# Moving the GpSimd waits on evacuated convolution tiles one block earlier in the FIR mixing loop of weights_fir

A Trainium2 kernel in raw Bass, reviewed for correctness before it was run.

## The reference

~~~python
import numpy as np
import jax
import jax.numpy as jnp
def _softmax(x, axis=-1):
    return jax.nn.softmax(x, axis=axis)
def _gelu(x):
    return jax.nn.gelu(x, approximate=True)
def _silu(x):
    return jax.nn.silu(x)
def _sigmoid(x):
    return jax.nn.sigmoid(x)
def _layernorm(x, axis=-1, eps=1e-05):
    m = jnp.mean(x, axis=axis, keepdims=True)
    v = jnp.var(x, axis=axis, keepdims=True)
    return (x - m) / jnp.sqrt(v + eps)
def _scatter_add(tgt, idx, src, axis=0):
    return tgt.at[idx].add(src)
def _segment_sum(src, seg, n):
    return jax.ops.segment_sum(src, seg, n)
kernel_name = 'mk_seq_postln_d1_jaxref_r4_667b9b'
def setup_inputs(seed: int=0):
    np.random.seed(seed)
    _w = jnp.asarray
    def _L0_attn_setup():
        import jax, jax.numpy as jnp
        import numpy as np
        from jax.scipy.linalg import solve_triangular
        B, L, D, H = (1, 512, 256, 4)
        DK = DV = D // H
        CONV = 4
        FIR_S, FIR_M, FIR_L = (3, 15, 63)
        CHUNK = 32
        def _l2norm(x):
            return x * jax.lax.rsqrt(jnp.sum(x * x, -1, keepdims=True) + 1e-06)
        def _short_conv(x, w):
            K = w.shape[-1]
            l = x.shape[1]
            xp = jnp.pad(x, ((0, 0), (K - 1, 0), (0, 0)))
            y = sum((xp[:, j:j + l, :] * w[:, j] for j in range(K)))
            return jax.nn.silu(y)
        def _fir(x, filt):
            b, l, h, d = x.shape
            K = filt.shape[-1]
            xf = jnp.transpose(x.reshape(b, l, h * d), (0, 2, 1))
            y = jax.lax.conv_general_dilated(xf, filt.reshape(h * d, 1, K), (1,), [(K - 1, 0)], feature_group_count=h * d)
            return jnp.transpose(y, (0, 2, 1)).reshape(b, l, h, d)
        def _delta_rule_chunkwise(q, k, v, beta):
            b, h, Lq, dk = q.shape
            c = CHUNK
            n = Lq // c
            q = _l2norm(q)
            k = _l2norm(k)
            v = v * beta[..., None]
            kb = k * beta[..., None]
            rs = lambda t: t.reshape(b, h, n, c, t.shape[-1])
            qc, kc, vc, kbc = (rs(q), rs(k), rs(v), rs(kb))
            tri_strict = jnp.tril(jnp.ones((c, c), bool), -1)
            A = jnp.where(tri_strict, -(kbc @ jnp.swapaxes(kc, -1, -2)), 0.0)
            eye = jnp.eye(c, dtype=q.dtype)
            M = eye - A
            T = solve_triangular(M, jnp.broadcast_to(eye, M.shape), lower=True)
            u = T @ vc
            w = T @ kbc
            causal = jnp.tril(jnp.ones((c, c), bool))
            def step(S, inp):
                q_i, k_i, u_i, w_i = inp
                attn = jnp.where(causal, q_i @ jnp.swapaxes(k_i, -1, -2), 0.0)
                u_adj = u_i - w_i @ S
                o_i = q_i @ S + attn @ u_adj
                return (S + jnp.swapaxes(k_i, -1, -2) @ u_adj, o_i)
            S0 = jnp.zeros((b, h, dk, v.shape[-1]), q.dtype)
            mv = lambda t: jnp.moveaxis(t, 2, 0)
            _, o = jax.lax.scan(step, S0, (mv(qc), mv(kc), mv(u), mv(w)))
            return jnp.moveaxis(o, 0, 2).reshape(b, h, Lq, -1)
        def _rmsnorm(x, w, eps=1e-05):
            return x * jax.lax.rsqrt(jnp.mean(x * x, -1, keepdims=True) + eps) * w
        key = jax.random.key(seed)
        ks = jax.random.split(key, 16)
        wn = lambda k, shape, s: jax.random.normal(k, shape, jnp.float32) * s
        def fir_init(k, K):
            f = jnp.zeros((H, DV, K), jnp.float32).at[..., -1].set(1.0)
            return f + wn(k, (H, DV, K), 0.01)
        return {'hidden_states': jax.random.normal(ks[0], (B, L, D), jnp.float32), 'Wq': wn(ks[1], (D, D), 0.02), 'Wk': wn(ks[2], (D, D), 0.02), 'Wv': wn(ks[3], (D, D), 0.02), 'Wb': wn(ks[4], (H, D), 0.02), 'conv_q': wn(ks[5], (D, CONV), 0.1), 'conv_k': wn(ks[6], (D, CONV), 0.1), 'conv_v': wn(ks[7], (D, CONV), 0.1), 'fir_s': fir_init(ks[8], FIR_S), 'fir_m': fir_init(ks[9], FIR_M), 'fir_l': fir_init(ks[10], FIR_L), 'gate_w': wn(ks[11], (H, 5, D), 1.0 / np.sqrt(D)), 'gate_b': jnp.zeros((H, 5), jnp.float32), 'log_temp': jnp.zeros((H, 1), jnp.float32), 'eps_param': jnp.full((H, 1), 0.02, jnp.float32), 'norm_w': jnp.ones((DV,), jnp.float32), 'Wo': wn(ks[12], (D, D), 0.02)}
    _L0_attn_in = _L0_attn_setup()
    def _L0_ffn_setup():
        import jax, jax.numpy as jnp
        import numpy as np
        D_IN, D_HID = (256, 1024)
        def _ternary(key, shape):
            return jax.random.randint(key, shape, -1, 2).astype(jnp.float32)
        def _tlin(x, w, s):
            return jnp.einsum('bsi,oi->bso', x, w) * s
        key = jax.random.key(seed)
        ks = jax.random.split(key, 12)
        inv = lambda fan: 1.0 / np.sqrt(fan).astype(np.float32)
        return {'x': jax.random.normal(ks[0], (4, 512, D_IN), dtype=jnp.float32), 'w1_w': _ternary(ks[1], (D_HID, D_IN)), 'w1_s': jax.random.uniform(ks[2], (D_HID,), dtype=jnp.float32) * inv(D_IN), 'w2_w': _ternary(ks[3], (D_HID, D_IN)), 'w2_s': jax.random.uniform(ks[4], (D_HID,), dtype=jnp.float32) * inv(D_IN), 'h1_w': _ternary(ks[5], (D_HID, D_HID)), 'h1_s': jax.random.uniform(ks[6], (D_HID,), dtype=jnp.float32) * inv(D_HID), 'h2_w': _ternary(ks[7], (D_HID, D_HID)), 'h2_s': jax.random.uniform(ks[8], (D_HID,), dtype=jnp.float32) * inv(D_HID), 'w3_w': _ternary(ks[9], (D_IN, D_HID)), 'w3_s': jax.random.uniform(ks[10], (D_IN,), dtype=jnp.float32) * inv(D_HID)}
    _L0_ffn_in = _L0_ffn_setup()
    _d = {'L0_attn_hidden_states': _L0_attn_in['hidden_states'], 'L0_attn_Wq': _L0_attn_in['Wq'], 'L0_attn_Wk': _L0_attn_in['Wk'], 'L0_attn_Wv': _L0_attn_in['Wv'], 'L0_attn_Wb': _L0_attn_in['Wb'], 'L0_attn_conv_q': _L0_attn_in['conv_q'], 'L0_attn_conv_k': _L0_attn_in['conv_k'], 'L0_attn_conv_v': _L0_attn_in['conv_v'], 'L0_attn_fir_s': _L0_attn_in['fir_s'], 'L0_attn_fir_m': _L0_attn_in['fir_m'], 'L0_attn_fir_l': _L0_attn_in['fir_l'], 'L0_attn_gate_w': _L0_attn_in['gate_w'], 'L0_attn_gate_b': _L0_attn_in['gate_b'], 'L0_attn_log_temp': _L0_attn_in['log_temp'], 'L0_attn_eps_param': _L0_attn_in['eps_param'], 'L0_attn_norm_w': _L0_attn_in['norm_w'], 'L0_attn_Wo': _L0_attn_in['Wo'], 'L0_ffn_w1_w': _L0_ffn_in['w1_w'], 'L0_ffn_w1_s': _L0_ffn_in['w1_s'], 'L0_ffn_w2_w': _L0_ffn_in['w2_w'], 'L0_ffn_w2_s': _L0_ffn_in['w2_s'], 'L0_ffn_h1_w': _L0_ffn_in['h1_w'], 'L0_ffn_h1_s': _L0_ffn_in['h1_s'], 'L0_ffn_h2_w': _L0_ffn_in['h2_w'], 'L0_ffn_h2_s': _L0_ffn_in['h2_s'], 'L0_ffn_w3_w': _L0_ffn_in['w3_w'], 'L0_ffn_w3_s': _L0_ffn_in['w3_s']}
    _x0 = _d['L0_attn_hidden_states']
    _d['L0_attn_hidden_states'] = jax.random.normal(jax.random.fold_in(jax.random.key(seed), 1), (4, 2048, 256), dtype=_x0.dtype)
    del _x0
    return _d
def reference(L0_attn_hidden_states, L0_attn_Wq, L0_attn_Wk, L0_attn_Wv, L0_attn_Wb, L0_attn_conv_q, L0_attn_conv_k, L0_attn_conv_v, L0_attn_fir_s, L0_attn_fir_m, L0_attn_fir_l, L0_attn_gate_w, L0_attn_gate_b, L0_attn_log_temp, L0_attn_eps_param, L0_attn_norm_w, L0_attn_Wo, L0_ffn_w1_w, L0_ffn_w1_s, L0_ffn_w2_w, L0_ffn_w2_s, L0_ffn_h1_w, L0_ffn_h1_s, L0_ffn_h2_w, L0_ffn_h2_s, L0_ffn_w3_w, L0_ffn_w3_s):
    def _L0_attn_ref(hidden_states, Wq, Wk, Wv, Wb, conv_q, conv_k, conv_v, fir_s, fir_m, fir_l, gate_w, gate_b, log_temp, eps_param, norm_w, Wo):
        import jax, jax.numpy as jnp
        import numpy as np
        from jax.scipy.linalg import solve_triangular
        B, L, D, H = (1, 512, 256, 4)
        DK = DV = D // H
        CONV = 4
        FIR_S, FIR_M, FIR_L = (3, 15, 63)
        CHUNK = 32
        def _l2norm(x):
            return x * jax.lax.rsqrt(jnp.sum(x * x, -1, keepdims=True) + 1e-06)
        def _short_conv(x, w):
            K = w.shape[-1]
            l = x.shape[1]
            xp = jnp.pad(x, ((0, 0), (K - 1, 0), (0, 0)))
            y = sum((xp[:, j:j + l, :] * w[:, j] for j in range(K)))
            return jax.nn.silu(y)
        def _fir(x, filt):
            b, l, h, d = x.shape
            K = filt.shape[-1]
            xf = jnp.transpose(x.reshape(b, l, h * d), (0, 2, 1))
            y = jax.lax.conv_general_dilated(xf, filt.reshape(h * d, 1, K), (1,), [(K - 1, 0)], feature_group_count=h * d)
            return jnp.transpose(y, (0, 2, 1)).reshape(b, l, h, d)
        def _delta_rule_chunkwise(q, k, v, beta):
            b, h, Lq, dk = q.shape
            c = CHUNK
            n = Lq // c
            q = _l2norm(q)
            k = _l2norm(k)
            v = v * beta[..., None]
            kb = k * beta[..., None]
            rs = lambda t: t.reshape(b, h, n, c, t.shape[-1])
            qc, kc, vc, kbc = (rs(q), rs(k), rs(v), rs(kb))
            tri_strict = jnp.tril(jnp.ones((c, c), bool), -1)
            A = jnp.where(tri_strict, -(kbc @ jnp.swapaxes(kc, -1, -2)), 0.0)
            eye = jnp.eye(c, dtype=q.dtype)
            M = eye - A
            T = solve_triangular(M, jnp.broadcast_to(eye, M.shape), lower=True)
            u = T @ vc
            w = T @ kbc
            causal = jnp.tril(jnp.ones((c, c), bool))
            def step(S, inp):
                q_i, k_i, u_i, w_i = inp
                attn = jnp.where(causal, q_i @ jnp.swapaxes(k_i, -1, -2), 0.0)
                u_adj = u_i - w_i @ S
                o_i = q_i @ S + attn @ u_adj
                return (S + jnp.swapaxes(k_i, -1, -2) @ u_adj, o_i)
            S0 = jnp.zeros((b, h, dk, v.shape[-1]), q.dtype)
            mv = lambda t: jnp.moveaxis(t, 2, 0)
            _, o = jax.lax.scan(step, S0, (mv(qc), mv(kc), mv(u), mv(w)))
            return jnp.moveaxis(o, 0, 2).reshape(b, h, Lq, -1)
        def _rmsnorm(x, w, eps=1e-05):
            return x * jax.lax.rsqrt(jnp.mean(x * x, -1, keepdims=True) + eps) * w
        b, l, d = hidden_states.shape
        q = _short_conv(hidden_states @ Wq.T, conv_q).reshape(b, l, H, DK)
        k = _short_conv(hidden_states @ Wk.T, conv_k).reshape(b, l, H, DK)
        v_direct = _short_conv(hidden_states @ Wv.T, conv_v).reshape(b, l, H, DV)
        beta = jax.nn.sigmoid(hidden_states @ Wb.T)
        tp = lambda t: jnp.transpose(t, (0, 2, 1, 3))
        delta_out = tp(_delta_rule_chunkwise(tp(q), tp(k), tp(v_direct), jnp.transpose(beta, (0, 2, 1))))
        local_s = _fir(v_direct, fir_s)
        local_m = _fir(v_direct, fir_m)
        local_l = _fir(v_direct, fir_l)
        logits = jnp.einsum('bld,hpd->blhp', hidden_states, gate_w) + gate_b
        temp = jnp.exp(log_temp).reshape(1, 1, H, 1)
        probs = jax.nn.softmax(logits / temp, -1)
        eps = jnp.clip(eps_param, 0.0, 0.2).reshape(1, 1, H, 1)
        probs = probs * (1.0 - 5.0 * eps) + eps
        o = probs[..., 0:1] * local_s + probs[..., 1:2] * local_m + probs[..., 2:3] * local_l + probs[..., 3:4] * delta_out + probs[..., 4:5] * v_direct
        o = _rmsnorm(o, norm_w)
        return o.reshape(b, l, H * DV) @ Wo.T
    def _L0_ffn_ref(x, w1_w, w1_s, w2_w, w2_s, h1_w, h1_s, h2_w, h2_s, w3_w, w3_s):
        import jax, jax.numpy as jnp
        import numpy as np
        D_IN, D_HID = (256, 1024)
        def _ternary(key, shape):
            return jax.random.randint(key, shape, -1, 2).astype(jnp.float32)
        def _tlin(x, w, s):
            return jnp.einsum('bsi,oi->bso', x, w) * s
        h = jax.nn.silu(_tlin(x, w1_w, w1_s)) * _tlin(x, w2_w, w2_s)
        h = jax.nn.gelu(_tlin(h, h1_w, h1_s), approximate=False)
        h = jax.nn.gelu(_tlin(h, h2_w, h2_s), approximate=False)
        return _tlin(h, w3_w, w3_s)
    x = L0_attn_hidden_states
    x = _layernorm(x + _L0_attn_ref(x, L0_attn_Wq, L0_attn_Wk, L0_attn_Wv, L0_attn_Wb, L0_attn_conv_q, L0_attn_conv_k, L0_attn_conv_v, L0_attn_fir_s, L0_attn_fir_m, L0_attn_fir_l, L0_attn_gate_w, L0_attn_gate_b, L0_attn_log_temp, L0_attn_eps_param, L0_attn_norm_w, L0_attn_Wo), axis=-1)
    x = _layernorm(x + _L0_ffn_ref(x, L0_ffn_w1_w, L0_ffn_w1_s, L0_ffn_w2_w, L0_ffn_w2_s, L0_ffn_h1_w, L0_ffn_h1_s, L0_ffn_h2_w, L0_ffn_h2_s, L0_ffn_w3_w, L0_ffn_w3_s), axis=-1)
    return x
_drawn_inputs = setup_inputs
def setup_inputs(seed=0):
    import zlib
    import numpy as np
    out = dict(_drawn_inputs(seed))
    spreads = {'L0_attn_gate_b': (0.0, 0.721),
     'L0_attn_log_temp': (0.0, 0.8),
     'L0_attn_eps_param': (0.019999999552965164, 0.6),
     'L0_attn_norm_w': (1.0, 0.2)}
    factors = {'L0_attn_Wb': 4.478,
     'L0_ffn_w1_w': 8.0,
     'L0_ffn_w1_s': 8.0,
     'L0_ffn_w2_w': 8.0,
     'L0_ffn_w2_s': 8.0,
     'L0_ffn_h1_w': 8.0,
     'L0_ffn_h1_s': 8.0,
     'L0_ffn_h2_w': 8.0,
     'L0_ffn_h2_s': 8.0,
     'L0_ffn_w3_w': 8.0,
     'L0_ffn_w3_s': 8.0}
    for name, (base, spread) in spreads.items():
        noise = np.random.default_rng([zlib.crc32(name.encode()), seed]).standard_normal(out[name].shape)
        drawn = base * np.exp(spread * noise) if base else spread * noise
        out[name] = jnp.asarray(drawn.astype(out[name].dtype))
    for name, factor in factors.items():
        out[name] = (out[name] * factor).astype(out[name].dtype)
    return out
~~~

## The kernel before

This version passed the check below.

Parts that the change does not touch are left out, as marked.

~~~python
import concourse.bass as bass
from concourse import mybir
from contextlib import ExitStack
f32 = mybir.dt.float32
f32r = mybir.dt.float32r
i32 = mybir.dt.int32
ALU = mybir.AluOpType
ACT = mybir.ActivationFunctionType
AX = mybir.AxisListType
P = 128
BATCH, SEQ, D, HEADS = 4, 2048, 256, 4
DK = D // HEADS
KT = D // P
STEPS = SEQ // P
TOK = BATCH * P
CONV = 4
HALO = CONV - 1
XW = P + HALO
FIRS = (3, 15, 63)
NF = len(FIRS)
WIN = 64
FIRPAD = 3 * WIN
FCH = 8
CH = 32
NQ = P // CH
BH = BATCH * KT
NS = 2 * BH
GRP = STEPS * NS
SLOTS = GRP * NQ // P
HID = 1024
HT = HID // P
NGATE = HEADS * 5
NRAW = NGATE + HEADS + HEADS
LN_EPS = 1e-5
L2_EPS = 1e-6
C_ID, C_OFF, C_ATT, C_DIAG, C_ONE, C_SEL, C_END = 0, P, 2 * P, 3 * P, 3 * P + CH, 3 * P + 2 * CH, 3 * P + 2 * CH + 2
W1, W2, H1, H2, W3 = 0, KT * HID, 2 * KT * HID, 2 * KT * HID + HT * HID, 2 * KT * HID + 2 * HT * HID
W_END = W3 + HT * D
class Stage:
    def __init__(self, nc, sems):
        self.nc, self.ctx, self.sems = nc, ExitStack(), sems
    def sb(self, name, shape, dt=f32):
        return self.ctx.enter_context(self.nc.sbuf_tensor(name, shape, dt))
    def ps(self, name, shape):
        return self.ctx.enter_context(self.nc.psum_tensor(name, shape, f32))
    def sem(self, name):
        return self.sems.enter_context(self.nc.semaphore(name))
# ... lines 48 to 56 left out
def project(nc, sems, io, keep):
    st = Stage(nc, sems)
    with st.ctx:
# ... lines 60 to 86 left out
        NL = 4
        CB = 3 * KT
        with nc.Block() as block:
# ... lines 90 to 185 left out
            def _(act):
# ... lines 187 to 220 left out
                for p in range(2):
                    act.sem_inc(k_stored[p], 16)
                step(0, 0, 0, False, True)
                step(1, 1, 0, True, True)
# ... lines 225 to 229 left out
            def _(dve):
                dve.wait_ge(loaded, 16 * NL)
                dve.sem_inc(conv_done, 2)
                dve.sem_inc(small_out, 1)
                dve.sem_inc(vtok_out, 1)
                for p in range(2):
                    dve.sem_inc(v_stored[p], 16)
                def convolution(t, cb):
                    dve.wait_ge(tap_done, t * CB + cb + 1)
# ... lines 239 to 267 left out
            @block.gpsimd
            def _(pool):
                nc.gpsimd.memset(zero[:, :, :], 0.0).then_inc(zeroed, 1)
                def squares(t, p, first):
                    pool.wait_ge(silu_done, t * CB + KT)
                    if not first:
                        pool.wait_ge(small_ready, t)
                    nc.gpsimd.tensor_tensor(sq[:, :, :], yT[p][:, 0:KT, :], yT[p][:, 0:KT, :],
                                            ALU.mult).then_inc(sq_done, 1)
                squares(0, 0, True)
                squares(1, 1, False)
                with pool.Fori(1, STEPS // 2) as i:
                    for p in range(2):
                        squares(i * 2 + p, p, False)
def weights_fir(nc, sems, io, keep):
    st = Stage(nc, sems)
    with st.ctx:
# ... lines 285 to 306 left out
        ident = const[:, C_ID:C_ID + P]
        NT = STEPS * BATCH
        NG = DK // FCH
        lgf = lg[:, :, :, :].rearrange("p t h f -> p (t h) f")
        blocks = gdiag[:, :, :].rearrange("p t (s j) -> p (t s) j", j=CH)
        tri = gdiag[:, :, :].rearrange("p t n -> p (t n)").rearrange("p (s i j) -> p s i j", i=CH, j=CH)
        picked = prod[:, :].rearrange("p (g j) -> p g j", j=CH)
        turned_inv = prod[:, :].rearrange("p (s c i) -> p s c i", c=CH, i=CH)
        FIRST = [WIN + 1 - k for k in FIRS]
        gam_ps = conv[0][:, 0, 0:GRP].rearrange("p (g n) -> p g n", g=GRP // P)
        pw_ps = conv[1][:, 0:2, :].rearrange("p b n -> p (b n)")[:, 0:HEADS * NF * WIN]
        def streams(ap):
            return ap.rearrange("p (t b) (k r) -> p t r (b k)", t=STEPS, r=2)
        prm_in, exps, roots = st.sem("p2_prm_in"), st.sem("p2_exps"), st.sem("p2_roots")
        chain, to_exp, to_root, pw_done = st.sem("p2_chain"), st.sem("p2_to_exp"), st.sem("p2_to_root"), st.sem("p2_pw_done")
        diag_picked, masked, pick_used = st.sem("p2_diag_picked"), st.sem("p2_masked"), st.sem("p2_pick_used")
        diag_scaled, diag_stored, tri_in = st.sem("p2_diag_scaled"), st.sem("p2_diag_stored"), st.sem("p2_tri_in")
        inv_done, inv_stored, turned = st.sem("p2_inv_done"), st.sem("p2_inv_stored"), st.sem("p2_turned")
        tables_turned, tables_out = st.sem("p2_tables_turned"), st.sem("p2_tables_out")
        win_in, toe_in, toe_zero = st.pair("p2_win_in"), st.pair("p2_toe_in"), st.sem("p2_toe_zero")
        conv_ready, conv_out, scaled = st.sem("p2_conv_ready"), st.sem("p2_conv_out"), st.sem("p2_scaled")
        two_done, mixed_done, mixed_stored = st.sem("p2_two_done"), st.sem("p2_mixed_done"), st.sem("p2_mixed_stored")
        with nc.Block() as block:
            @block.sync
            def _(sp):
                src = io["prm"]
                sp.dma_start(prm[:, :], bass.AP(tensor=src.tensor, offset=0, ap=[[0, P], [1, NGATE + 2 * HEADS]])).then_inc(prm_in, 16)
                def windows(h, i):
                    e, b = i // BATCH, i % BATCH
                    src = io["v_s"]
                    sp.dma_start(win[h % 2][:, e * NT + b:e * NT + NT:BATCH, :],
                                 bass.AP(tensor=src.tensor, offset=(b * (SEQ + WIN) + e * WIN) * D + h * DK,
                                         ap=[[D, P], [2 * WIN * D, STEPS], [1, DK]])).then_inc(win_in[h % 2], 16)
                def toeplitz(n):
                    for f, k in enumerate(FIRS):
                        src = io["firp"]
                        sp.dma_start(toe[n % 2][FIRST[f]:, :, f, :],
                                     bass.AP(tensor=src.tensor, offset=(n * FCH * NF + f) * FIRPAD + FIRST[f],
                                             ap=[[1, P - FIRST[f]], [NF * FIRPAD, FCH], [1, WIN]])).then_inc(toe_in[n % 2], 16)
                def store(h):
                    sp.wait_ge(mixed_done, (h + 1) * NG + 2)
                    for e in range(2):
                        for b in range(BATCH):
                            dst = io["mix_s"][b].rearrange("(t e m) d -> e t m d", e=2, m=WIN)[e, :, :, h * DK:h * DK + DK]
                            sp.dma_start(dst, mixed[e * NT + b:e * NT + NT:BATCH, :, :]).then_inc(mixed_stored, 16)
                def blocks_out(name, buf):
                    for g in range(GRP // P):
                        sp.dma_start(io[name][g * P:g * P + P].rearrange("n q i j -> n q (i j)"),
                                     buf[:, g:SLOTS:GRP // P, :, :].rearrange("p q i j -> p q (i j)")).then_inc(inv_stored, 16)
                for i in range(2 * BATCH):
                    windows(0, i)
                sp.wait_ge(toe_zero, 2)
                toeplitz(0)
                toeplitz(1)
                for n in range(HEADS * NG):
                    h, g = n // NG, n % NG
                    sp.wait_ge(conv_ready, n + 1)
                    if n + 2 < HEADS * NG:
                        toeplitz(n + 2)
                    if h + 1 < HEADS:
                        windows(h + 1, g)
                    if g == 0 and h:
                        store(h - 1)
                    if n == HEADS * NG - 4:
                        sp.wait_ge(turned, GRP // P)
                        blocks_out("t_s", turned_inv)
                        sp.wait_ge(inv_done, GRP // P)
                        blocks_out("d_s", tri)
                store(HEADS - 1)
                sp.wait_ge(inv_stored, 16 * 2 * (GRP // P))
                sp.wait_ge(mixed_stored, 16 * 2 * BATCH * HEADS + 16)
            @block.tensor
            def _(pe):
                pe.wait_ge(diag_scaled, 1)
                for g in range(GRP // P):
                    nc.tensor.transpose(gam_ps[:, g, :], gam[:, :, :, :].rearrange("p t r s -> p (t r s)")[:, g * P:g * P + P], ident)
                pe.wait_ge(pw_done, 1)
                for h in range(HEADS):
                    for f in range(NF):
                        for e in range(2):
                            part = slice(e * WIN, e * WIN + WIN)
                            c = (h * NF + f) * WIN
                            last = nc.tensor.matmul(pw_ps[part, c:c + WIN], pw[part, h, f, :], ident[part, part],
                                                    start=True, stop=True)
                last.then_inc(tables_turned, 1)
                pe.wait_ge(tables_out, 2)
                with pe.Fori(0, HEADS // 2) as i:
                    for hp in range(2):
                        pe.wait_ge(win_in[hp], i * (32 * BATCH) + 32 * BATCH)
                        for g in range(NG):
                            n = (i * 2 + hp) * NG + g
                            pe.wait_ge(toe_in[g % 2], (n + (2 - g % 2)) * (8 * NF))
                            pe.wait_ge(conv_out, n + 1)
                            for c in range(FCH):
                                last = nc.tensor.matmul(conv[g % 2][:, c // 2, c % 2 * NF * WIN:(c % 2 + 1) * NF * WIN],
                                                        win[hp][:, :, g * FCH + c], toe[g % 2][:, c, :, :],
                                                        start=True, stop=True)
                            last.then_inc(conv_ready, 1)
            @block.scalar
            def _(act):
                act.wait_ge(prm_in, 16)
                nc.scalar.activation(itemp[:, :], prm[:, NGATE:NGATE + HEADS], ACT.Exp, scale=-1.0).then_inc(exps, 1)
                nc.scalar.activation(beta[:, :, :], raw[:, :, NGATE:NGATE + HEADS], ACT.Exp, scale=-1.0).then_inc(exps, 1)
                act.wait_ge(to_exp, 1)
                nc.scalar.activation(lgf, lgf, ACT.Exp).then_inc(exps, 1)
                act.wait_ge(to_root, 1)
                nc.scalar.activation(scales[:, 0, :, :].rearrange("p t (b h) -> p (t b) h", b=BATCH), ssk[:, :, :], ACT.Sqrt)
                nc.scalar.activation(rq[:, :, :], rq[:, :, :], ACT.Sqrt).then_inc(roots, 1)
                act.wait_ge(diag_scaled, 1)
                act.dma_start(io["a_s"], blocks).then_inc(diag_stored, 16)
                act.wait_ge(tables_turned, 1)
                nc.scalar.activation(gamT[:, :, :], gam_ps, ACT.Copy).then_inc(tables_out, 1)
                nc.scalar.activation(pwT[:, :, :].rearrange("p h (f m) -> p (h f) m", m=WIN)[:, :, ::-1],
                                     pw_ps.rearrange("p (n m) -> p n m", m=WIN), ACT.Copy).then_inc(tables_out, 1)
                act.sem_inc(conv_out, 2)
                act.sem_inc(mixed_done, 2)
                act.wait_ge(diag_stored, 16)
                for q in range(NQ):
                    for g in range(GRP // P):
                        act.dma_start(tri[:, q * (GRP // P) + g, :, :],
                                      io["a_s"][q * CH:q * CH + CH, g * P:g * P + P, :].rearrange("i g j -> g i j")
                                      ).then_inc(tri_in, 16)
                with act.Fori(0, HEADS * NG // 2) as i:
                    for j in range(2):
                        n = i * 2 + j
                        act.wait_ge(conv_ready, n + 1)
                        act.wait_ge(mixed_done, n + 1)
                        nc.scalar.activation(outs[j][:, :, :].rearrange("p (k e) n -> p k e n", e=2),
                                             conv[j][:, :, 0:2 * NF * WIN].rearrange("p k (e n) -> p k e n", e=2),
                                             ACT.Copy).then_inc(conv_out, 1)
            @block.vector
            def _(dve):
                n = [0]
                def link(ins):
                    n[0] += 1
                    ins.then_inc(chain, 1)
                    dve.wait_ge(chain, n[0])
                nc.vector.tensor_scalar(rq[:, :, :], raw[:, :, NGATE + HEADS:NRAW], L2_EPS, None, ALU.add)
                nc.vector.tensor_tensor(picked, blocks, bcast_mid(const[:, C_ONE:C_ONE + CH], GRP), ALU.mult).then_inc(diag_picked, 1)
                dve.wait_ge(prm_in, 16)
                link(nc.vector.tensor_tensor(lg[:, :, :, :].rearrange("p t h f -> p t (h f)"), raw[:, :, 0:NGATE],
                                             bcast_mid(prm[:, 0:NGATE], NT), ALU.add))
                dve.wait_ge(exps, 1)
                link(nc.vector.tensor_tensor(lg[:, :, :, :], lg[:, :, :, :],
                                             bcast(bcast_mid(itemp[:, :], NT), 5), ALU.mult))
                link(nc.vector.tensor_reduce(mx[:, :], lgf, AX.X, ALU.max))
                nc.vector.tensor_tensor(lgf, lgf, bcast(mx[:, :], 5), ALU.subtract).then_inc(to_exp, 1)
                link(nc.vector.tensor_scalar(eps[:, :], prm[:, NGATE + HEADS:NGATE + 2 * HEADS], 0.0, 0.2, ALU.max, ALU.min))
                link(nc.vector.tensor_scalar(slope[:, :], eps[:, :], -5.0, 1.0, ALU.mult, ALU.add))
                dve.wait_ge(exps, 2)
                link(nc.vector.tensor_scalar(beta[:, :, :], beta[:, :, :], 1.0, None, ALU.add))
                link(nc.vector.reciprocal(beta[:, :, :], beta[:, :, :]))
                dve.wait_ge(diag_picked, 1)
                link(nc.vector.tensor_reduce(kk[:, :, :, :].rearrange("p t r s -> p (t r s)"), picked, AX.X, ALU.add))
                for par in range(2):
                    last = nc.vector.tensor_scalar(streams(ssk[:, :, :])[:, :, par, :], kk[:, :, par, :], L2_EPS, None, ALU.add)
                last.then_inc(to_root, 1)
                dve.wait_ge(to_root, 1)
                link(nc.vector.reciprocal(half[:, :, :], ssk[:, :, :]))
                link(nc.vector.tensor_tensor(half[:, :, :], half[:, :, :], beta[:, :, :], ALU.mult))
                for par in range(2):
                    last = nc.vector.tensor_copy(gam[:, :, par, :], streams(half[:, :, :])[:, :, par, :])
                link(last)
                dve.wait_ge(masked, 1)
                nc.vector.tensor_tensor(blocks, blocks, bcast(gam[:, :, :, :].rearrange("p t r s -> p (t r s)"), CH),
                                        ALU.mult).then_inc(diag_scaled, 1)
                dve.wait_ge(exps, 3)
                link(nc.vector.tensor_reduce(mx[:, :], lgf, AX.X, ALU.add))
                link(nc.vector.reciprocal(mx[:, :], mx[:, :]))
                link(nc.vector.tensor_tensor(lgf, lgf, bcast(mx[:, :], 5), ALU.mult))
                link(nc.vector.tensor_tensor(lg[:, :, :, :], lg[:, :, :, :], bcast(bcast_mid(slope[:, :], NT), 5), ALU.mult))
                nc.vector.tensor_tensor(pw[:, :, :, :].rearrange("p h f t -> p t h f"), lg[:, :, :, :],
                                        bcast(bcast_mid(eps[:, :], NT), 5), ALU.add).then_inc(pw_done, 1)
                dve.wait_ge(pw_done, 1)
                dve.wait_ge(roots, 1)
                link(nc.vector.reciprocal(rq[:, :, :], rq[:, :, :]))
                nc.vector.tensor_tensor(scales[:, 1, :, :].rearrange("p t (b h) -> p (t b) h", b=BATCH), rq[:, :, :],
                                        pw[:, :, 3, :].rearrange("p h t -> p t h"), ALU.mult)
                def inverse_row(i):
                    pr = prod[:, 0:SLOTS * i * i].rearrange("p (s c j) -> p s c j", s=SLOTS, c=i)
                    a = tri[:, :, i, 0:i]
                    a = bass.AP(tensor=a.tensor, offset=a.offset, ap=[a.ap[0], a.ap[1], [0, i], a.ap[2]])
                    link(nc.vector.tensor_tensor(pr, tri[:, :, 0:i, 0:i].rearrange("p s j c -> p s c j"), a, ALU.mult))
                    link(nc.vector.tensor_reduce(tri[:, :, i:i + 1, 0:i].rearrange("p s o c -> p s (o c)"), pr, AX.X, ALU.add))
                dve.wait_ge(tri_in, 16 * SLOTS)
                link(nc.vector.memset(tri.rearrange("p s i j -> p s (i j)")[:, :, 0:CH * CH:CH + 1], 1.0))
                for i in range(1, CH):
                    inverse_row(i)
                dve.wait_ge(tables_out, 2)
                for g in range(GRP // P):
                    part = tri[:, g:SLOTS:GRP // P, :, :]
                    w = gamT[:, g, :].rearrange("p (q c) -> p q c", q=NQ)
                    nc.vector.tensor_tensor(turned_inv[:, g:SLOTS:GRP // P, :, :], part.rearrange("p q i c -> p q c i"), bcast(w, CH),
                                            ALU.mult).then_inc(turned, 1)
                dve.wait_ge(turned, GRP // P)
                for g in range(GRP // P):
                    part = tri[:, g:SLOTS:GRP // P, :, :]
                    w = gamT[:, g, :]
                    w = bass.AP(tensor=w.tensor, offset=w.offset, ap=[w.ap[0], [CH, NQ], [0, CH], [1, CH]])
                    nc.vector.tensor_tensor(part, part, w, ALU.mult).then_inc(inv_done, 1)
            @block.gpsimd
            def _(pool):
                for i in range(2):
                    nc.gpsimd.memset(toe[i][:, :, :, :], 0.0).then_inc(toe_zero, 1)
                pool.wait_ge(diag_picked, 1)
                nc.gpsimd.tensor_tensor(blocks, blocks, bcast_mid(const[:, C_DIAG:C_DIAG + CH], GRP), ALU.mult).then_inc(masked, 1)
                pool.sem_inc(mixed_stored, 16)
                with pool.Fori(0, HEADS) as h:
                    for g in range(NG):
                        n = h * NG + g
                        part = outs[g % 2][:, :, :].rearrange("p c (f m) -> p f c m", f=NF)
                        pool.wait_ge(conv_out, n + 3)
                        nc.gpsimd.tensor_tensor(outs[g % 2][:, :, :], outs[g % 2][:, :, :],
                                                bcast_mid(pwT[:, bass.ds(h, 1), :].rearrange("p o n -> p (o n)"), FCH),
                                                ALU.mult).then_inc(scaled, 1)
                        pool.wait_ge(scaled, n + 1)
                        nc.gpsimd.tensor_tensor(two[g % 2][:, :, :], part[:, 0, :, :], part[:, 1, :, :], ALU.add).then_inc(two_done, 1)
                        pool.wait_ge(two_done, n + 1)
                        if g == 0:
                            pool.wait_ge(mixed_stored, h * (16 * 2 * BATCH) + 16)
                        nc.gpsimd.tensor_tensor(mixed[:, ::-1, g * FCH:g * FCH + FCH].rearrange("p m c -> p c m"), two[g % 2][:, :, :],
                                                part[:, 2, :, :], ALU.add).then_inc(mixed_done, 1)
def delta(nc, sems, io, keep):
    st = Stage(nc, sems)
    with st.ctx:
        wo = st.sb("wo", [P, KT, D])
        wo_raw = st.sb("wo_raw", [P, KT, D])
        norm_w = st.sb("norm_w", [P, 1])
        power = st.sb("power", [P, NS])
        head_eps = st.sb("head_eps", [P, NS])
        ln_eps = st.sb("ln_eps", [P, BATCH])
        qk = [st.sb(f"qk{i}", [P, 2 * KT, TOK]) for i in range(2)]
        ktok = [st.sb(f"kt{i}", [P, BATCH, D]) for i in range(2)]
        vtok = [st.sb(f"vt{i}", [P, BATCH, D]) for i in range(2)]
        xres = [st.sb(f"xres{i}", [P, BATCH, D]) for i in range(2)]
        mix = [st.sb(f"mix{i}", [P, BATCH, D]) for i in range(2)]
        ddiag = [st.sb(f"ddiag{i}", [P, NS, P]) for i in range(2)]
        tdiag = [st.sb(f"tdiag{i}", [P, NS, P]) for i in range(2)]
        lt = st.sb("lt", [P, NS, P])
        nmat = st.sb("nmat", [P, NS, P])
        r1 = st.sb("r1", [P, NS, P])
        r2 = st.sb("r2", [P, NS, P])
        tt = [st.sb(f"tt{i}", [P, NS, P]) for i in range(2)]
        att = [st.sb(f"att{i}", [P, NS, P]) for i in range(2)]
        v2 = [st.sb(f"v2{i}", [P, NS, DK]) for i in range(2)]
        x0 = st.sb("x0", [P, BH, 2, DK])
        us = st.sb("us", [P, BH, 2, DK])
        S = st.sb("S", [P, BH, 2, DK])
        o = st.sb("o", [P, BH, 2, DK])
        osq = st.sb("osq", [P, BH, 2, DK])
        ss = st.sb("ss", [P, NS])
        oT = st.sb("oT", [P, KT, TOK])
        y = [st.sb(f"y{i}", [P, BATCH, D]) for i in range(2)]
        stats = st.sb("stats", [P, BATCH, 6])
        mv = st.sb("mv", [P, BATCH, 2])
        rstd = st.sb("rstd", [P, BATCH])
        R = [st.ps(f"R{i}", [P, 4, P]) for i in range(4)]
        X = [st.ps(f"X{i}", [P, BH // 2, 2, DK]) for i in range(2)]
        Y = [st.ps(f"Y{i}", [P, BH // 2, 2, DK]) for i in range(2)]
        SI = Y[0][:, :, :, :].rearrange("p s r d -> p (s r) d")
        const, scales = keep["const"], keep["scales"]
        ident = const[:, C_ID:C_ID + P]
        off_mask, att_mask = const[:, C_OFF:C_OFF + P], const[:, C_ATT:C_ATT + P]
        def rounds(pre, tail):
            k, n, q, a, b, c = ([(kind, g, "act" if kind == "N" else "dve") for g in range(4)] for kind in "KNQABC")
            t, w = ([(kind, g, "act" if kind == "T" else "dve") for g in range(2)] for kind in "TW")
            return (k if pre else []) + (t if tail else []) + (n if pre else []) + (w if tail else []) + (q + a + b + c if pre else [])
        PRE, FULL, LAST = rounds(True, False), rounds(True, True), rounds(False, True)
        def used(seq, engine, n=None):
            return sum(e == engine for _, _, e in seq[:n])
        power_set, par_in, wo_done, s_zero, d_zero = (st.sem(f"p3_{n}") for n in ("power_set", "par_in", "wo_done", "s_zero", "d_zero"))
        qk_in, kt_in, vt_in, x_in, mix_in, d_in = (st.pair(f"p3_{n}_in") for n in ("qk", "kt", "vt", "x", "mix", "d"))
        round_ready, dve_out, act_out = st.sem("p3_round_ready"), st.sem("p3_dve_out"), st.sem("p3_act_out")
        x_ready, x_done, y_ready, u_done = (st.sem(f"p3_{n}") for n in ("x_ready", "x_done", "y_ready", "u_done"))
        o_ready, s_ready, s_done, o_done = (st.sem(f"p3_{n}") for n in ("o_ready", "s_ready", "s_done", "o_done"))
        v2_done, direct_done, prep_done = st.sem("p3_v2_done"), st.sem("p3_direct_done"), st.sem("p3_prep_done")
        mixed, sq_done, ss_done, rs_done, on_done, st_done, pool_link = (
            st.sem(f"p3_{n}") for n in ("mixed", "sq_done", "ss_done", "rs_done", "on_done", "st_done", "pool_link"))
        y_done, var_done, rstd_done, x1_done = (st.sem(f"p3_{n}") for n in ("y_done", "var_done", "rstd_done", "x1_done"))
        x1_stored = st.pair("p3_x1_stored")
        NPRE, NFULL = len(PRE), len(FULL)
        MID = STEPS - 2
        def base(t, seq_count):
            pre, full = seq_count(PRE), seq_count(FULL)
            return (t - 1) * full + 2 * pre if isinstance(t, int) else t * full + (2 * pre - full)
        def dve_base(t):
            return base(t, lambda s: used(s, "dve"))
        def act_base(t):
            return base(t, lambda s: used(s, "act"))
        with nc.Block() as block:
            @block.sync
            def _(sp):
                sp.dma_start(wo_raw[:, :, :], io["w_o"]).then_inc(par_in, 16)
                sp.dma_start(norm_w[:, :], io["norm_w"]).then_inc(par_in, 16)
                def load(t, p):
                    sp.dma_start(qk[p][:, :, :], row(io["qk_s"], t)).then_inc(qk_in[p], 16)
                    sp.wait_ge(d_zero, 4)
                    for q in range(NQ):
                        part = slice(q * CH, q * CH + CH)
                        sp.dma_start(ddiag[p][part, :, part], io["d_s"][bass.ds(t * NS, NS), q].rearrange("s i j -> i s j")).then_inc(d_in[p], 16)
                        sp.dma_start(tdiag[p][part, :, part], io["t_s"][bass.ds(t * NS, NS), q].rearrange("s i j -> i s j")).then_inc(d_in[p], 16)
                    sp.dma_start(vtok[p][:, :, :], io["v_s"][:, bass.ds(t * P + WIN, P), :].rearrange("b p d -> p b d")).then_inc(vt_in[p], 16)
                    sp.dma_start(ktok[p][:, :, :], row(io["k_s"], t)).then_inc(kt_in[p], 16)
                def load_mix(t, p):
                    sp.dma_start(mix[p][:, :, :], io["mix_s"][:, bass.ds(t * P, P), :].rearrange("b p d -> p b d")).then_inc(mix_in[p], 16)
                def load_x(t, p):
                    sp.dma_start(xres[p][:, :, :], io["x"][:, bass.ds(t * P, P), :].rearrange("b p d -> p b d")).then_inc(x_in[p], 16)
                def next_loads(t, p):
                    sp.wait_ge(s_ready, t + 1)
                    load(t + 2, p)
                    sp.wait_ge(mixed, t + 1)
                    load_mix(t + 2, p)
                def store(t, p):
                    sp.wait_ge(x1_done, t + 1)
                    sp.dma_start(row(io["x1_s"], t), y[p][:, :, :]).then_inc(x1_stored[p], 16)
                for t in range(2):
                    load(t, t)
                    load_mix(t, t)
                    load_x(t, t)
                next_loads(0, 0)
                with sp.Fori(0, MID // 2 - 1) as i:
                    for j in range(2):
                        t = i * 2 + 1 + j
                        next_loads(t, 1 - j)
                        store(t - 1, j)
                        load_x(t + 1, j)
                t = MID - 1
                next_loads(t, 1)
                for t in range(MID - 1, MID + 1):
                    store(t - 1, (t - 1) % 2)
                    load_x(t + 1, (t + 1) % 2)
                for t in range(STEPS - 2, STEPS):
                    store(t, t % 2)
                for p in range(2):
                    sp.wait_ge(x1_stored[p], 8 * STEPS + 16)
            @block.tensor
            def _(pe):
                def bank_free(seq, r, dve0, act0):
                    if r >= 4:
                        before, engine = seq[:r - 3], seq[r - 4][2]
                        pe.wait_ge(dve_out if engine == "dve" else act_out, (dve0 if engine == "dve" else act0) + used(before, engine))
                    elif not isinstance(dve0, int) or dve0:
                        pe.wait_ge(dve_out, dve0 - 3 + r)
                def empties(seq, kind, g):
                    r = next(i for i, x in enumerate(seq) if x[:2] == (kind, g))
                    return used(seq, seq[r][2], r + 1)
                def run(kinds, seq, t, p, n, tp, dve0, act0):
                    for r, (kind, g, _) in enumerate(seq):
                        if kind not in kinds:
# ... lines 656 to 801 left out
            def _(dve):
                nc.vector.memset(S[:, :, :, :], 0.0).then_inc(s_zero, 1)
                dve.wait_ge(par_in, 32)
                nc.vector.tensor_scalar(wo[:, :, :], wo_raw[:, :, :], norm_w[:, 0:1], None, ALU.mult).then_inc(wo_done, 1)
                dve.sem_inc(s_done, 2)
                dve.sem_inc(o_done, 2)
                for p in range(2):
                    dve.sem_inc(x1_stored[p], 16)
                def evacuate(kind, seq, round0, p):
                    for g in range(4):
# ... lines 812 to 908 left out
            @block.gpsimd
            def _(pool):
                for p in range(2):
                    for buf in (ddiag[p], tdiag[p]):
# ... lines 913 to 915 left out
                nc.gpsimd.memset(power[:, :], -0.5).then_inc(power_set, 1)
                pool.wait_ge(power_set, 1)
                def prep(t, p, n):
                    pool.wait_ge(vt_in[p], n * 16 + 16)
                    sk = scales[:, 0, bass.ds(t, 1), :].rearrange("p o s -> p (o s)")
                    by_head = vtok[p][:, :, :].rearrange("p b (h d) -> p (b h) d", h=HEADS)
                    nc.gpsimd.tensor_tensor(v2[p][:, :, :], by_head, bcast(sk, DK), ALU.mult).then_inc(v2_done, 1)
                    dir_ = vtok[p][:, :, :].rearrange("p b (h d) -> p b h d", h=HEADS)
                    p4 = keep["pw"][:, :, 4, bass.ds(t * BATCH, BATCH)].rearrange("p h b -> p b h")
                    pool.wait_ge(v2_done, t + 1)
                    nc.gpsimd.tensor_tensor(dir_, dir_, bcast(p4, DK), ALU.mult).then_inc(direct_done, 1)
                    pool.wait_ge(mix_in[p], n * 16 + 16)
                    pool.wait_ge(direct_done, t + 1)
                    nc.gpsimd.tensor_tensor(mix[p][:, :, :], mix[p][:, :, :], vtok[p][:, :, :], ALU.add).then_inc(prep_done, 1)
                def norm(t, links):
                    pool.wait_ge(ss_done, t + 1)
                    nc.gpsimd.tensor_tensor(ss[:, :], ss[:, :], head_eps[:, :], ALU.add).then_inc(pool_link, 1)
                    pool.wait_ge(pool_link, links)
                    nc.gpsimd.tensor_tensor(ss[:, :], ss[:, :], power[:, :], ALU.pow).then_inc(rs_done, 1)
                def tail(t, links):
                    pool.wait_ge(var_done, t + 1)
                    nc.gpsimd.tensor_tensor(rstd[:, :], mv[:, :, 1:2].rearrange("p b o -> p (b o)"), ln_eps[:, :],
                                            ALU.add).then_inc(pool_link, 1)
                    pool.wait_ge(pool_link, links)
                    nc.gpsimd.tensor_tensor(rstd[:, :], rstd[:, :], power[:, 0:BATCH], ALU.pow).then_inc(rstd_done, 1)
                prep(0, 0, 0)
                prep(1, 1, 0)
                norm(0, 1)
                with pool.Fori(0, MID // 2) as i:
                    for j in range(2):
                        t = i * 2 + 1 + j
                        pool.wait_ge(x_done, t * 2)
                        prep(t + 1, j, i + 1)
                        norm(t, t * 2)
# ... lines 950 to 954 left out
def round_weights(nc, sems, io, wr, flag, total):
    st = Stage(nc, sems)
    with st.ctx:
        CW = 2048
        NCH = W_END // CW
        NRAWS = 4
# ... lines 961 to 1001 left out
def ffn(nc, sems, io, keep):
    outer = Stage(nc, sems)
    with outer.ctx:
# ... lines 1005 to 1015 left out
        B = [outer.ps(f"B{i}", [P, TOK]) for i in range(4)]
        O = outer.ps("O", [P, BATCH, D])
        T = outer.ps("T", [P, KT, TOK])
# ... lines 1019 to 1037 left out
        BLOCKS = 3 * HT
        F0 = 4
        SLOTS_T = 4 * HT
        WBLOCKS = 3 * HT + KT
# ... lines 1042 to 1047 left out
        with nc.Block() as block:
# ... lines 1049 to 1212 left out
            def _(dve):
                dve.wait_ge(par_in, 32)
                dve.sem_inc(f_ready, F0)
                dve.sem_inc(o_free, 1)
                dve.sem_inc(blk_used, 2)
                for p in range(2):
                    dve.sem_inc(out_stored[p], 16)
                def split(t):
                    dve.wait_ge(xh_done, t + 1)
# ... lines 1222 to 1292 left out
            @block.gpsimd
            def _(pool):
                nc.gpsimd.memset(ln_eps[:, :], LN_EPS)
                nc.gpsimd.memset(power[:, :], -0.5).then_inc(power_set, 1)
                pool.wait_ge(power_set, 1)
                def tail(t):
                    pool.wait_ge(var_done, t + 1)
                    nc.gpsimd.tensor_tensor(rstd[:, :], mv[:, :, 1:2].rearrange("p b o -> p (b o)"), ln_eps[:, :],
                                            ALU.add).then_inc(rs_link, 1)
                    pool.wait_ge(rs_link, t + 1)
                    nc.gpsimd.tensor_tensor(rstd[:, :], rstd[:, :], power[:, :], ALU.pow).then_inc(rstd_done, 1)
                def emit(general):
                    with pool.Fori(0, STEPS) as t:
                        tail(t)
                either(pool, emit)
def build(nc, io):
    sems = ExitStack()
# ... lines 1310 to 1355 left out
SCRATCH = {
# ... lines 1357 to 1366 left out
def kernel(**inputs):
# ... lines 1368 to 1372 left out
    io = {k[3:]: nc.dram_tensor(k, v.shape, f32, kind="ExternalInput").ap() for k, v in arrays.items()}
    for k, shape in SCRATCH.items():
        io[k] = nc.dram_tensor(k, shape, f32).ap()
    io["out"] = nc.dram_tensor("out", (BATCH, SEQ, D), f32, kind="ExternalOutput").ap()
# ... lines 1377 to 1380 left out
~~~

## The change

The GpSimd loop that mixes the three FIR outputs used to wait at the head of each block for ScalarE to evacuate that block from PSUM. The change waits for block 0 once before the loop. Inside each block, just before the last add, it then waits for the next block's evacuation, so the next block's multiply starts with no wait in front of it. The last trip has no next block, so ScalarE adds one extra count to `conv_out` after its loop to let that wait finish.

~~~diff
--- before.py
+++ after.py
@@ -433,8 +433,9 @@
                         act.wait_ge(mixed_done, n + 1)
                         nc.scalar.activation(outs[j][:, :, :].rearrange("p (k e) n -> p k e n", e=2),
                                              conv[j][:, :, 0:2 * NF * WIN].rearrange("p k (e n) -> p k e n", e=2),
                                              ACT.Copy).then_inc(conv_out, 1)
+                act.sem_inc(conv_out, 1)
             @block.vector
             def _(dve):
                 n = [0]
                 def link(ins):
@@ -510,19 +511,20 @@
                     nc.gpsimd.memset(toe[i][:, :, :, :], 0.0).then_inc(toe_zero, 1)
                 pool.wait_ge(diag_picked, 1)
                 nc.gpsimd.tensor_tensor(blocks, blocks, bcast_mid(const[:, C_DIAG:C_DIAG + CH], GRP), ALU.mult).then_inc(masked, 1)
                 pool.sem_inc(mixed_stored, 16)
+                pool.wait_ge(conv_out, 3)
                 with pool.Fori(0, HEADS) as h:
                     for g in range(NG):
                         n = h * NG + g
                         part = outs[g % 2][:, :, :].rearrange("p c (f m) -> p f c m", f=NF)
-                        pool.wait_ge(conv_out, n + 3)
                         nc.gpsimd.tensor_tensor(outs[g % 2][:, :, :], outs[g % 2][:, :, :],
                                                 bcast_mid(pwT[:, bass.ds(h, 1), :].rearrange("p o n -> p (o n)"), FCH),
                                                 ALU.mult).then_inc(scaled, 1)
                         pool.wait_ge(scaled, n + 1)
                         nc.gpsimd.tensor_tensor(two[g % 2][:, :, :], part[:, 0, :, :], part[:, 1, :, :], ALU.add).then_inc(two_done, 1)
                         pool.wait_ge(two_done, n + 1)
+                        pool.wait_ge(conv_out, n + 4)
                         if g == 0:
                             pool.wait_ge(mixed_stored, h * (16 * 2 * BATCH) + 16)
                         nc.gpsimd.tensor_tensor(mixed[:, ::-1, g * FCH:g * FCH + FCH].rearrange("p m c -> p c m"), two[g % 2][:, :, :],
                                                 part[:, 2, :, :], ALU.add).then_inc(mixed_done, 1)
~~~

## The check

The check is the build for the chip, then a run in the instruction-level simulator with its race detector on. The run must end, and the outputs must be finite and agree with the reference within bounds. The ways it can end:

A. it passes
B. a data race: two accesses to the same memory (SBUF, PSUM or DRAM) that nothing orders, a PSUM bank conflict among them
C. a semaphore race: a wait that different increments can meet, or an increment or clear that is not ordered with a wait and can change what the wait sees
D. deadlock or hang: instructions wait on each other for ever, whether the build finds the cycle, the simulator stops, or the run times out
E. NaN or inf turns up in an output or on the way
F. wrong values: finite, but they differ from the reference by more than the check allows
G. a read of memory that was never written or still holds another tile's data, or an access out of bounds
H. the build refuses the kernel: no space, an operand or instruction that the hardware rules do not allow, or a check of the builder such as low-precision accumulation
I. the chip stops the program with an error

## The review, before the run

**Counts on `conv_out`.** ScalarE primes it with `act.sem_inc(conv_out, 2)`, and each of the 32 evacuations adds 1. Once evacuation n has finished, the count is n+3. PE still waits for n+1, which means evacuation n-2, so `conv[g % 2]` is protected as before. GpSimd waits for 3 before the loop and for n+4 in block n. At n = 31 that is 35, against 2 + 32 + 1 = 35 increments. The total is enough.

**Deadlock.** Block n on GpSimd needs evacuation n+1. That evacuation waits `mixed_done >= n+2`, and with the priming of 2 this means block n-1 is done. It also needs PE block n+1, which needs evacuation n-1, a Toeplitz tile already requested and, at the first block of a head, that head's window tiles. At a head boundary SP issues `toeplitz(n + 2)` and `windows(h + 1, g)` before `store(h - 1)`. The store waits for block 8h-1, which now needs evacuation 8h. SP has already seen `conv_ready >= 8h+1`, so that evacuation can run. No cycle.

**`outs`.** For n < 31 with ordinary increments, the wait for n+3 in block n-1 precedes block n's multiply and proves evacuation n. ScalarE overwrites `outs[j]` for n+2 only after `mixed_done >= n+3`, so block n is finished. Safe.

**`two`, `mixed`, `pwT`.** Evacuation n implies block n-2 finished, so `two[g % 2]` may be rewritten. `mixed` still waits on `mixed_stored` at g = 0. `pwT` is written by ScalarE before evacuation 0, which the initial wait for 3 covers. Safe.

**The tail increment.** This place deserves the least trust. `act.sem_inc(conv_out, 1)` comes after the loop and is a separate semaphore instruction, not a `.then_inc` on the last activation. The Trainium skill's PSUM page says that semaphore operations run on the sequencer, which waits only for earlier instructions to be dispatched. An increment trailing an engine instruction is therefore no completion signal. Nothing between evacuation 31 and the tail increment waits for that evacuation to finish.

With numbers:
- Evacuation 31 is dispatched once `mixed_done >= 32`, so block 29 is finished. Block 29 had waited for 33, so evacuation 30 is finished. The count is 33.
- Two increments are now outstanding: evacuation 31's at completion and the tail's at dispatch. No order is enforced between them.
- In block 30 GpSimd executes `pool.wait_ge(conv_out, n + 4)`, that is 34. It should mean that evacuation 31 is done, yet 33 plus the tail increment also gives 34.
- Block 31 then multiplies `outs[1]` in place with no wait of its own. The only guard on it is that ambiguous 34. The wait for 35 comes after the multiply and one add, too late for it.

Typical timing would hide this. Block 30's multiply and add cover 1536 and 512 elements per partition on GpSimd, and evacuation 31 probably finishes meanwhile. Values would then be right, but the race detector should object to a wait that either of two unordered increments can meet. It might instead report the consequence, ScalarE's write of `outs[1]` against GpSimd's read. It passes only if the simulator treats `sem_inc` as ordered behind the completion of earlier ScalarE work. The kernel's existing `sem_inc` calls do not test that. Those visible in this phase prime their counters ahead of the increments they share them with.

A sound form would have ScalarE wait for `conv_out >= 34` before the extra increment, or skip the wait in the last block together with the extra increment.

**Shapes, dtypes, numerics, space.** No operand or buffer changed, and arithmetic is identical.

Chances: A 22%, B 15%, C 57%, D 2%, E 1%, F 1%, G 1%, H 1%, I 0%.

Forecast: C.

## The result

The version failed with a semaphore race.

~~~text
SemaphoreRace: Pool (I-2117) waits for semaphore $149 p2_conv_out >= 34, which can be met by Activation (I-1841) (incremented it to 34) and also by Activation (I-1844) (incremented it to 35): on hardware the wait may pass after either.
~~~

## The repair

A later version passed the same check. Against the failing version:

~~~diff
--- before.py
+++ after.py
@@ -428,18 +428,19 @@
                                       ).then_inc(tri_in, 16)
                 with act.Fori(0, HEADS * NG // 2) as i:
                     for j in range(2):
                         n = i * 2 + j
                         act.wait_ge(conv_ready, n + 1)
                         act.wait_ge(mixed_done, n + 1)
                         nc.scalar.activation(outs[j][:, :, :].rearrange("p (k e) n -> p k e n", e=2),
                                              conv[j][:, :, 0:2 * NF * WIN].rearrange("p k (e n) -> p k e n", e=2),
                                              ACT.Copy).then_inc(conv_out, 1)
+                act.wait_ge(conv_out, HEADS * NG + 2)
                 act.sem_inc(conv_out, 1)
             @block.vector
             def _(dve):
                 n = [0]
                 def link(ins):
                     n[0] += 1
                     ins.then_inc(chain, 1)
                     dve.wait_ge(chain, n[0])
                 nc.vector.tensor_scalar(rq[:, :, :], raw[:, :, NGATE + HEADS:NRAW], L2_EPS, None, ALU.add)
~~~

## Why

**The fault.** Two lines cause it together: `act.sem_inc(conv_out, 1)` after ScalarE's loop, and `pool.wait_ge(conv_out, n + 4)` inside GpSimd's loop.

The sizes give the counts. `NG` is 64 / 8 = 8, and with `HEADS` = 4 there are 32 blocks. ScalarE primes `conv_out` with 2, and each evacuation adds 1 through `.then_inc(conv_out, 1)` when it completes. That makes 34 after evacuation 31, and the trailing increment makes 35.

GpSimd needs the 35 because block 31 waits for 31 + 4. Without the extra count that wait could never be met. The extra count is therefore needed, but nothing holds it back until evacuation 31 has finished.

The events run as follows:
- Evacuation 31 starts only after `mixed_done` has reached 32, which with the priming of 2 means that block 29 is finished.
- Block 29 waited for 33 before its last add, so evacuation 30 is counted. The count stands at 33.
- ScalarE issues evacuation 31 and then the trailing increment. One counts at completion of the activation, the other is a separate semaphore instruction, and no wait stands between them.
- In block 30 GpSimd waits for 34. That value is 33 plus evacuation 31, or 33 plus the trailing increment.

This is what the message states. A wait for 34 on `p2_conv_out` occurs on GpSimd only at n = 30. In the simulated run I-1841 took the count to 34 and I-1844 took it to 35. By count and by program order these are evacuation 31 and the trailing increment. The simulator happened to see the intended order, and the checker objects that nothing enforces it.

The wait matters because block 31's in-place multiply on `outs[1]` has no other guard. The wait that used to stand before the multiply, `pool.wait_ge(conv_out, n + 3)`, was removed. Block 31's wait for 35 comes after the multiply and the first add. If the early increment meets the 34, GpSimd may read and write `outs[1]` while ScalarE still writes it.

Earlier trips are sound. Up to block 29 the wait for n + 4 can be met only by evacuation n+1, because the trailing increment is issued after evacuation 31, which itself starts only when block 29 is finished.

**The repair.** It consists of one line, `act.wait_ge(conv_out, HEADS * NG + 2)`, which waits for 34 before the extra count. At that point only the priming and the 32 completed evacuations can have produced 34. Block 30's wait then has a single meaning, and block 31's wait for 35 is met only by the increment behind it.

This is a cure and does not merely silence the check: the extra count now really follows the completion of evacuation 31. It adds no cycle, since evacuation 31 depends on block 29 on GpSimd and on PE's block 31, and neither depends on the trailing count. The repaired version differs from the failing one in this line alone and passed, so the check found no fault in the placement of GpSimd's waits once the last count was ordered.

Leaving out the wait in the last block together with the extra increment should also serve (not run).

**Not settled.** No run shows wrong values in the failing version. Nothing shows whether moving the waits makes the kernel faster.

## On a chip

It could do harm: the PSUM page of the Trainium skill says a semaphore operation runs on the sequencer, which waits only until earlier engine instructions are dispatched, so the extra count can land before evacuation 31 is done and release block 31's multiply onto `outs[1]` too early. Whether values would come out wrong depends on timing, and no run on a chip is shown.

## The review in hindsight

The review was right, in letter and in cause. The deciding step was "Two increments are now outstanding: evacuation 31's at completion and the tail's at dispatch", followed by the count that lets 33 plus either one meet block 30's wait for 34. The tool named exactly that wait and that pair. Its first proposed form, a wait for `conv_out >= 34` before the extra increment, is the repair that passed.

One side remark is weaker than it sounds: "Typical timing would hide this." It assumes that evacuation 31 starts near the beginning of block 30, as soon as `mixed_done` reaches 32. The line `act.wait_ge(conv_ready, n + 1)` also holds evacuation 31 until PE has finished its block 31. If PE is late enough, the activation and the trailing increment are issued when block 30's multiply and first add are already over. Only block 30's last add then stands between the released wait and block 31's multiply. The forecast did not rest on this remark.

## What to carry to other kernels

When a loop is made to wait one item ahead and an extra count is added so that the last wait can finish, ask which earlier wait that extra count could also meet. Make the engine wait for the full count of real completions before adding the extra one. For the last two trips, list every increment that can still be outstanding and check that each wait value can be reached in one way only.
